# A change to a kernel

A Trainium2 kernel in raw Bass. Each change is traced through the code before it is run; then its result is given, and at the end why.

## The inputs

From the reference program:

~~~python
kernel_name = 'mk_gnn_preln_d4_gnn_r32_c1ab6c'
~~~

The reference program's inputs, by name, type and shape:

~~~text
x: float32 [3125, 128]
src: int32 [103125]
dst: int32 [103125]
edge_type_8: int32 [103125]
L0_gnn_W_root: float32 [128, 128]
L0_gnn_W_rel: float32 [128, 128]
L0_gnn_b_rel: float32 [128]
L0_gnn_gamma: float32 [128]
L0_gnn_beta: float32 [128]
L1_gnn_W_self0: float32 [128, 128]
L1_gnn_W_neigh0: float32 [128, 128]
L1_gnn_b0: float32 [128]
L1_gnn_W_self1: float32 [128, 128]
L1_gnn_W_neigh1: float32 [128, 128]
L1_gnn_b1: float32 [128]
L2_gnn_W_src: float32 [128, 128]
L2_gnn_b_src: float32 [128]
L2_gnn_W_dst: float32 [128, 128]
L2_gnn_b_dst: float32 [128]
L2_gnn_att: float32 [8, 16]
L2_gnn_bias_out: float32 [128]
L2_gnn_ln_gamma: float32 [128]
L2_gnn_ln_beta: float32 [128]
L3_gnn_w1: float32 [8, 128, 128]
L3_gnn_sl1: float32 [128, 128]
L3_gnn_b1: float32 [128]
L3_gnn_w2: float32 [8, 128, 128]
L3_gnn_sl2: float32 [128, 128]
L3_gnn_b2: float32 [128]
~~~

## The kernel

This version passes the check below. Parts that the changes do not touch are left out, as marked.

~~~python
from contextlib import ExitStack
import concourse.bass as bass
from concourse import mybir
F32 = mybir.dt.float32
I32 = mybir.dt.int32
F16 = mybir.dt.float16
B16 = mybir.dt.bfloat16
ALU = mybir.AluOpType
ACT = mybir.ActivationFunctionType
AX = mybir.AxisListType
ENG = mybir.EngineType
P = 128
N = 3125
E = 103125
NT = -(-N // P)
NP = NT * P
LAST = N - (NT - 1) * P
ET = -(-E // P)
U = 13
IT = ET // U
PARTS = ((0, 3), (3, 6), (6, 9), (9, 11), (11, U))
W = 4096 + P
PAIRS = 33
PW = PAIRS * P
PIECES = 2 * ET
PT = U
RING = 3
SEG = 4 * P
R = 8
HEADS = 8
HD = P // HEADS
RW = P + HEADS
NCH = 8
CH = NP // NCH
EPS = 1e-5
BIG = 1e30
STRIDE = 512 - P
BANKS = 8
LAST_TILE = [(E - N + STRIDE * (j + 1) - 1) // P for j in range(BANKS - 1)] + [ET - 1]
LASTFIRST = NP - P
HI = NT
WD = 4
CELLS = HI * WD
KT = 7
STEPS_OF = 19
SLOTS = STEPS_OF + 1
EPOCHS = 84
MOMENTS_FROM, VARIANCE_AT, ROOT_AT, SHIFT_AT, RELU_FROM = 16, 42, 44, 48, 54
STEPS = EPOCHS * STEPS_OF
QUARTER = STEPS // 4
GROUP = 4
WINDOWS = EPOCHS // GROUP
SPANNED = GROUP * STEPS_OF + 1
CHUNK = 112
CHUNKS = 7
DST = CHUNK * WD
BLOCKS = CHUNK * CHUNKS
assert (WINDOWS - 1) * GROUP * STEPS_OF - (ET - 1) >= CHUNK and RELU_FROM + NT <= EPOCHS
assert EPOCHS % GROUP == 0 and STEPS % 4 == 0 and STEPS >= ET + BLOCKS - 1 and KT * P >= BLOCKS
assert BLOCKS * WD >= N and SLOTS % 4 == 0 and SLOTS // 4 * CELLS <= 512
assert PIECES <= PT * P and N + ET + P - 1 <= PW and ET % U == 0 and ET * P >= E and CH * 4 <= 2048
class Lane:
    def __init__(self, eng, sem):
        self.eng, self.sem, self.n = eng, sem, 0
    def after(self, *marks):
        if self.n:
            self.eng.wait_ge(self.sem, self.n)
        for sem, n in marks:
            self.eng.wait_ge(sem, n)
        return self.eng
    def need(self, *marks):
        for sem, n in marks:
            self.eng.wait_ge(sem, n)
        return self.eng
    def did(self, ins):
        ins.then_inc(self.sem, 1)
        self.n += 1
        return (self.sem, self.n)
    def now(self):
        return (self.sem, self.n)
class Dma:
    def __init__(self, sem):
        self.sem, self.n = sem, 0
    def did(self, ins):
        ins.then_inc(self.sem, 16)
        self.n += 16
        return (self.sem, self.n)
    def now(self):
        return (self.sem, self.n)
def build(nc, a, out):
    with ExitStack() as ctx:
        def sem(name):
            return ctx.enter_context(nc.semaphore(name))
        def sb(name, shape, dt=F32):
            return ctx.enter_context(nc.sbuf_tensor(name, shape, dt))
        V = Lane(nc.vector, sem("s_dve"))
        A = Lane(nc.scalar, sem("s_act"))
        T = Lane(nc.tensor, sem("s_pe"))
        G = Lane(nc.gpsimd, sem("s_pool"))
# ... lines 100 to 103 left out
        START = 16
# ... lines 105 to 109 left out
        X = sb("X", [P, NT, P])
        H = sb("H", [P, NT, P])
        trio = sb("trio", [P, 3 * NP])
        HT = trio[:, 0:NP]
# ... lines 114 to 136 left out
        Wt = {n: sb("w_" + n, [P, P]) for n in ("L0_rel", "L0_root", "L1_s0", "L1_n0", "L1_s1", "L1_n1",
                                                "L3_sl1", "L3_sl2")}
        wrel = sb("wrel", [P, R, P])
        bcol = {n: sb("c_" + n, [P, 1]) for n in ("L0_b_rel", "L0_gamma", "L0_beta",
                                                    "L3_b1", "L3_b2")}
# ... lines 142 to 150 left out
        sums = ctx.enter_context(nc.psum_tensor("sums", [P, BANKS * 512], F32))
        pb = [sums[:, i * 512:(i + 1) * 512] for i in range(BANKS)]
        bank = sums[:, :].rearrange("p (j c) -> p j c", c=512)
        def dram(name, shape, dt=F32):
            return nc.dram_tensor(name, shape, dt, kind="Internal").ap()
        adj = dram("adj", [P, (KT * P + SPANNED) * CELLS])
        xs_t, xd_t = dram("xs_t", [NP, RW]), dram("xd_t", [W, RW])
        rel_t = [dram(f"rel_table{j}", [R * NP, P]) for j in (0, 1)]
# ... lines 159 to 173 left out
        def tmp(stack, name, shape, dt=F32):
            return stack.enter_context(nc.sbuf_tensor(name, shape, dt))
# ... lines 176 to 224 left out
        for dst, k in ((Wt["L0_rel"], "L0_gnn_W_rel"), (Wt["L0_root"], "L0_gnn_W_root"),
                       (w_sd[:, 0:P], "L2_gnn_W_src"), (w_sd[:, RW:RW + P], "L2_gnn_W_dst"),
                       (Wt["L3_sl1"], "L3_gnn_sl1"), (Wt["L3_sl2"], "L3_gnn_sl2")):
# ... lines 228 to 234 left out
        for dst, k in ((bfull["L1_b0"], "L1_gnn_b0"), (bfull["L1_b1"], "L1_gnn_b1"),
                       (b_sd[:, 0:P], "L2_gnn_b_src"), (b_sd[:, RW:RW + P], "L2_gnn_b_dst"),
                       (bfull["L2_bias_out"], "L2_gnn_bias_out"), (bfull["L2_ln_gamma"], "L2_gnn_ln_gamma"),
                       (bfull["L2_ln_beta"], "L2_gnn_ln_beta")):
# ... lines 239 to 264 left out
        V.did(V.after().scalar_tensor_tensor(out=starts[:, :], in0=starts[:, :], scalar=float(ET - 1), in1=pid[:, :],
                                             op0=ALU.min, op1=ALU.add))
# ... lines 267 to 275 left out
        def quarters(t):
            return t.rearrange("p (j c) -> p j c", c=QUARTER)
# ... lines 278 to 281 left out
        V.did(V.after().scalar_tensor_tensor(out=digits[:, 0], in0=hi_i[:, 0], scalar=-float(P), in1=srow[:, :, :],
                                             op0=ALU.mult, op1=ALU.add))
# ... lines 284 to 341 left out
        V.did(V.after().scalar_tensor_tensor(out=step, in0=step, scalar=float(512 - SLOTS // 4 * CELLS), in1=jr,
                                             op0=ALU.mult, op1=ALU.add))
# ... lines 344 to 353 left out
        V.did(V.after(dsts).scalar_tensor_tensor(out=quarters(rels), in0=quarters(bs[:, :]), scalar=-float(WD),
                                                 in1=bank[:, 4:8, 0:QUARTER], op0=ALU.mult, op1=ALU.add))
        V.did(V.after().tensor_scalar(inside, rels, 0.0, None, ALU.is_ge))
        V.did(V.after().scalar_tensor_tensor(out=inside, in0=rels, scalar=float(WD), in1=inside,
                                             op0=ALU.is_lt, op1=ALU.mult))
        V.did(V.after(looked).scalar_tensor_tensor(out=quarters(rels), in0=bank[:, 0:4, 0:QUARTER], scalar=float(WD),
                                                   in1=quarters(rels), op0=ALU.mult, op1=ALU.add))
# ... lines 361 to 369 left out
        last_evac = {b: wt_ready for b in (4, 5, 6, 7)}
        rot = [0]
        def groups(per_bank=4):
            for g in range(0, NT, per_bank):
                b = 4 + rot[0] % 4
                rot[0] += 1
                yield b, list(range(g, min(g + per_bank, NT)))
        def turn(src_tiles, evac, *marks):
            T.need(*marks)
            for b, tiles in groups():
                T.need(last_evac[b])
                for j, t in enumerate(tiles):
                    m = T.did(nc.tensor.transpose(pb[b][:, j * P:(j + 1) * P], src_tiles(t), ident[:, :]))
                last_evac[b] = evac(pb[b][:, 0:len(tiles) * P], tiles, m)
        def product(terms, evac, *marks, per_bank=4, width=P):
            T.need(*marks)
            for b, tiles in groups(per_bank):
                T.need(last_evac[b])
                w = width
                for j, t in enumerate(tiles):
                    for n, (lhs, rhs) in enumerate(terms):
                        m = nc.tensor.matmul(pb[b][:, j * w:(j + 1) * w], lhs[:, t * P:(t + 1) * P], rhs,
                                             start=(n == 0), stop=(n == len(terms) - 1))
                    m = T.did(m)
                last_evac[b] = evac(pb[b][:, 0:len(tiles) * w], tiles, m)
        def tiles_of(arr, tiles):
            return arr[:, tiles[0]:tiles[-1] + 1, :].rearrange("p t d -> p (t d)")
        def cols_of(arr, tiles):
            return arr[:, tiles[0] * P:(tiles[-1] + 1) * P]
        def to(dst, view, func=ACT.Copy):
            def evac(ps, tiles, m):
                A.need(m)
                return A.did(nc.scalar.activation(view(dst, tiles), ps, func))
            return evac
        def add_to_x(ps, tiles, m):
            V.after(m)
            xv = tiles_of(X, tiles)
            return V.did(nc.vector.tensor_tensor(xv, xv, ps, ALU.add))
        def plus_row(dst, row, then=None):
            def evac(ps, tiles, m):
                V.after(m)
                w = row.shape[1]
                rb = row[:, :].unsqueeze(1).to_broadcast([P, len(tiles), w])
                m = V.did(nc.vector.tensor_tensor(dst[:, tiles[0]:tiles[-1] + 1, :],
                                                  ps.rearrange("p (t d) -> p t d", d=w), rb, ALU.add))
                return then(tiles, m) if then else m
            return evac
        def plus_own(ps, tiles, m):
            V.after(m)
            m = V.did(nc.vector.tensor_tensor(tiles_of(H, tiles), ps, tiles_of(B1, tiles), ALU.add))
            A.did(A.after(m).activation(tiles_of(H, tiles), tiles_of(H, tiles), ACT.Relu))
            return m
        def tile_moments(src, tiles):
            V.after()
            for t in tiles:
                m = V.did(nc.vector.bn_stats(halves_of[:, t, :], src[:, t, :]))
            return m
        def table_of(function):
            A.did(nc.scalar.activation(spare[:, :], ones[:, 0:1], function))
        def rows_variance(lo, hi):
            (me, se), (mo, so) = ((halves_of[:, lo:hi, j], halves_of[:, lo:hi, j + 1]) for j in (1, 4))
            twice_mean, diff, var = (st[n][:, lo:hi] for n in ("sum", "diff", "var"))
            V.did(V.after().tensor_tensor(diff, me, mo, ALU.subtract))
            V.did(nc.vector.tensor_tensor(var, se, so, ALU.add))
            V.did(nc.vector.tensor_tensor(twice_mean, me, mo, ALU.add))
            V.did(V.after().scalar_tensor_tensor(out=diff, in0=diff, scalar=P / 4.0, in1=diff, op0=ALU.mult, op1=ALU.mult))
            V.did(V.after().tensor_tensor(var, var, diff, ALU.add))
            return V.did(V.after().tensor_scalar(var, var, 1.0 / P, EPS, ALU.mult, ALU.add))
        def rows_shift(lo, hi, *marks):
            V.did(V.after(*marks).reciprocal(st["rstd"][:, lo:hi], st["sd"][:, lo:hi]))
            return V.did(V.after().scalar_tensor_tensor(out=st["shift"][:, lo:hi], in0=st["sum"][:, lo:hi], scalar=-0.5,
                                                        in1=st["rstd"][:, lo:hi], op0=ALU.mult, op1=ALU.mult))
        def join_moments(lo, hi):
            m = rows_variance(lo, hi)
            m = A.did(A.after(m).activation(st["sd"][:, lo:hi], st["var"][:, lo:hi], ACT.Sqrt))
            return rows_shift(lo, hi, m)
        def relu_tiles(tiles):
            for t in tiles:
                m = A.did(nc.scalar.activation(H[:, t, :], X[:, t, :], ACT.Relu, bias=st["shift"][:, t:t + 1],
                                               scale=st["rstd"][:, t:t + 1]))
            return m
        def turn_tiles(tiles, m, on_vector=True):
            b = 4 + rot[0] % 4
            rot[0] += 1
# ... lines 454 to 463 left out
        def relu_and_turn(lo, hi, joined):
            A.need(joined)
            for g in range(lo, hi, 4):
                tiles = list(range(g, min(g + 4, hi)))
                m = turn_tiles(tiles, relu_tiles(tiles))
            return m
        s_tab = Dma(sem("s_tab"))
        def slot(t):
            return (rows if t % (2 * U) < U else win)[:, t % U, :]
        def slot_sem(t):
            return (s_row if t % (2 * U) < U else s_odd)[t % U]
        def round_hots(i):
            return (hot, pbc)[i % 2]
        def zeros_into_banks(start, stop):
            for j in range(BANKS):
                w = 1 if stop else 512
                m = nc.tensor.matmul(pb[j][:, 0:w], zeros[:, 0:P], zeros[:, 0:w], start=start, stop=stop)
            return T.did(m)
        def clear_banks():
            T.need(A.now(), V.now())
            return zeros_into_banks(start=True, stop=False)
        def sum_in_banks(table, index, ready, at_close):
            hots0, summed0 = cnt[hots_n], cnt[summed_n]
            got0 = {s: cnt[s] for s in (*s_row, *s_odd)}
            def gather_rows_of_tiles():
                nc.gpsimd.wait_ge(*tabled)
                nc.gpsimd.wait_ge(*ready)
                for t in range(ET):
                    nc.gpsimd.wait_ge(summed_n, summed0 + max(0, t - 2 * U + 1))
                    nc.gpsimd.indirect_dma_start(
                        slot(t), None, table[:, :],
                        bass.IndirectOffsetOnAxis(ap=index[:, t:t + 1], axis=0)).then_inc(slot_sem(t), 16)
            def compare_rounds():
                nc.vector.wait_ge(summed_n, summed0)
                for i in range(IT):
                    if i > 1:
                        nc.vector.wait_ge(summed_n, summed0 + (i - 1) * U)
                    for k in range(U):
                        t = i * U + k
                        made = nc.vector.tensor_scalar(round_hots(i)[:, k, :], iota[:, :], rel[:, t:t + 1], None,
                                                       ALU.is_equal)
                    made.then_inc(hots_n, 1)
            def places(i):
                return nc.values_load_multi_w_load_instructions(
                    offrow[0:1, i, 0:U], engines=(ENG.PE,), min_val=0, max_val=BANKS * 512 - P,
                    skip_runtime_bounds_check_because="clamped on the chip")[1]
            def add_tiles():
                nc.tensor.wait_ge(*placed)
                place = places(0)
                for i in range(IT):
                    nc.tensor.wait_ge(hots_n, hots0 + i + 1)
                    for k in range(U):
                        t = i * U + k
                        nc.tensor.wait_ge(slot_sem(t), got0[slot_sem(t)] + 16 * (t // (2 * U) + 1))
                        nc.tensor.matmul(sums[:, bass.ds(place[k], P)], slot(t), round_hots(i)[:, k, :],
                                         start=False, stop=False).then_inc(summed_n, 1)
                        if t in LAST_TILE:
                            j = LAST_TILE.index(t)
                            closed = T.did(nc.tensor.matmul(pb[j][:, 0:1], zeros[:, 0:P], zeros[:, 0:1],
                                                            start=False, stop=True))
                            at_close(j, closed, (summed_n, summed0 + t + 1))
                    if i < IT - 1:
# ... lines 526 to 533 left out
        def own_into_banks(w):
            clear_banks()
            for j in range(BANKS):
                lo = j * STRIDE
                n = STRIDE if j < BANKS - 1 else 512
                nc.tensor.matmul(pb[j][:, 0:n], Wt[w][:, :], HT[:, lo:lo + n], start=False, stop=False)
        def fold_bank(j, dst, relu=False, **bias):
            lo, own = j * STRIDE, P if j else 0
            end = STRIDE if j < BANKS - 1 else 512
            plain = ACT.Identity if bias else ACT.Copy
            m = A.did(nc.scalar.activation(dst[:, lo + own:lo + end], pb[j][:, own:end], ACT.Relu if relu else plain, **bias))
            if j < BANKS - 1:
                m = A.did(nc.scalar.activation(dst[:, lo + STRIDE:lo + 512], pb[j][:, STRIDE:512], plain, **bias))
            if j:
                head = dst[:, lo:lo + P]
                m = V.did(V.after(m).tensor_tensor(head, head, pb[j][:, 0:P], ALU.add))
                if relu:
                    m = V.did(V.after().tensor_scalar(head, head, 0.0, None, ALU.max))
            return m
        def tiles_of_bank(j):
            return list(range(3 * j, 3 * j + 3 if j < BANKS - 1 else NT))
        def turn_bank(j, src, folded, add):
            T.need(folded[j])
            tiles = tiles_of_bank(j)
            for i, t in enumerate(tiles):
                m = T.did(nc.tensor.transpose(pb[j][:, i * P:(i + 1) * P], src[:, t * P:(t + 1) * P], ident[:, :]))
            last_evac[j] = add(pb[j][:, 0:len(tiles) * P], tiles, m)
            return tiles
        early.close()
        build = ExitStack()
        filled = [tmp(build, "adj_window", [P, SPANNED * CELLS]), arena[:, 0:SPANNED * CELLS]]
        LO, CELL = P * STEPS_OF // 2, STEPS_OF * CELLS // 2
        hot_lo = [t[:, 0:LO].bitcast(F16).rearrange("p (l k) -> p l k", k=STEPS_OF) for t in (B1T, HT)]
        hot_cell = [B1T[:, LO + j * CELL:LO + (j + 1) * CELL].bitcast(F16).rearrange("p (k c) -> p k c", c=CELLS)
                    for j in (0, 1)]
        G.need(V.now(), T.now(), A.now())
        wiped = [G.did(nc.gpsimd.memset(filled[j][:, SLOTS * CELLS * (1 - j):], 0.0)) for j in (0, 1)]
        ehot_n, estep_n, ebuilt_n, eout_n = sem("s_epoch_hots"), sem("s_epoch_steps"), sem("s_epoch_built"), sem("s_epoch_out")
        s_adj = sem("s_adj_stored")
        root_n = sem("s_first_root")
        s_held = [Dma(sem("s_chunk0")), Dma(sem("s_chunk1"))]
        held = [None, arena[:, :].rearrange("p (b h w) -> p b h w", h=HI, w=WD)]
        first_norm = {}
        def compare_epochs():
            V.after()
            for e in range(EPOCHS):
                if e == 1:
                    V.need(s_seg.now())
                if e == MOMENTS_FROM:
                    V.need(s_x.now())
                if e > 1:
                    nc.vector.wait_ge(estep_n, e - 1)
                nc.vector.tensor_tensor(hot_lo[e % 2][:, :, :], iota_lo[:, :, :],
                                        los[:, e, :].unsqueeze(1).to_broadcast([P, P, STEPS_OF]), ALU.is_equal)
                nc.vector.tensor_tensor(hot_cell[e % 2][:, :, :],
                                        iota_cell[:, :].unsqueeze(1).to_broadcast([P, STEPS_OF, CELLS]),
                                        cells[:, e, :].unsqueeze(2).to_broadcast([P, STEPS_OF, CELLS]),
                                        ALU.is_equal).then_inc(ehot_n, 1)
                if MOMENTS_FROM <= e < MOMENTS_FROM + NT:
                    tile_moments(X, [e - MOMENTS_FROM])
                if e == VARIANCE_AT:
                    first_norm["variance"] = rows_variance(0, NT)
                if e == SHIFT_AT:
                    first_norm["shift"] = rows_shift(0, NT, (root_n, 1))
        def count_edges():
            T.need(stepped, A.now())
            for e in range(EPOCHS):
                half = sums[:, (e % 2) * 2048:(e % 2 + 1) * 2048]
                place = nc.values_load_multi_w_load_instructions(
                    steprow[0:1, e, 0:SLOTS], engines=(ENG.PE,), min_val=0, max_val=(SPANNED - 1) * CELLS,
                    skip_runtime_bounds_check_because="made on the chip from counts")[1]
                place = [nc.s_assert_within(v, 0, 2048 - CELLS, skip_runtime_bounds_check_because="made on the chip")
                         for v in place[:STEPS_OF]] + [place[STEPS_OF]]
                if e > 1:
                    nc.tensor.wait_ge(eout_n, e - 1)
                for j in range(4):
                    nc.tensor.matmul(half[:, j * 512:j * 512 + SLOTS // 4 * CELLS], zeros[:, 0:P],
                                     zeros[:, 0:SLOTS // 4 * CELLS], start=True, stop=False)
                nc.tensor.wait_ge(ehot_n, e + 1)
                for k in range(STEPS_OF):
                    m = nc.tensor.matmul(half[:, bass.ds(place[k], CELLS)], hot_lo[e % 2][:, :, k], hot_cell[e % 2][:, k, :],
                                         start=False, stop=False)
                m.then_inc(estep_n, 1)
                if e:
                    nc.tensor.wait_ge(eout_n, e)
                    nc.tensor.matmul(half[:, 0:CELLS], ident[:, :],
                                     filled[(e - 1) // GROUP % 2][:, bass.ds(place[STEPS_OF], CELLS)],
                                     start=False, stop=False)
                for j in range(4):
                    m = nc.tensor.matmul(half[:, j * 512:j * 512 + 1], zeros[:, 0:P], zeros[:, 0:1], start=False, stop=True)
                m.then_inc(ebuilt_n, 1)
        def move_out():
            A.need(stepped)
            for w in range(WINDOWS):
                at = nc.values_load_multi_w_load_instructions(
                    epochrow[0:1, w, 0:GROUP], engines=(ENG.Activation,), min_val=0,
                    max_val=(SPANNED - SLOTS) * CELLS, skip_runtime_bounds_check_because="made on the chip from counts")[1]
                if w == 0:
                    nc.scalar.wait_ge(*relled)
                elif w == 1:
                    nc.scalar.wait_ge(*wiped[1])
                elif w:
                    nc.scalar.wait_ge(s_adj, 16 * (w - 1))
                for g in range(GROUP):
                    e = w * GROUP + g
                    if e == 1:
                        nc.scalar.wait_ge(*wiped[0])
                    nc.scalar.wait_ge(ebuilt_n, e + 1)
                    if e:
                        nc.scalar.wait_ge(eout_n, e)
                    nc.scalar.activation(
                        filled[w % 2][:, bass.ds(at[g], SLOTS * CELLS)].rearrange("p (a c) -> p a c", a=4),
                        bank[:, (e % 2) * 4:(e % 2) * 4 + 4, 0:SLOTS // 4 * CELLS], ACT.Copy).then_inc(eout_n, 1)
                    if e == ROOT_AT:
                        A.need(first_norm["variance"])
                        nc.scalar.activation(st["sd"][:, :], st["var"][:, :], ACT.Sqrt).then_inc(root_n, 1)
                    if e == RELU_FROM:
                        A.need(first_norm["shift"])
                    if RELU_FROM <= e < RELU_FROM + NT:
                        first_norm["rows"] = relu_tiles([e - RELU_FROM])
        def store_windows():
            nc.sync.wait_ge(*stepped)
            for w in range(WINDOWS):
                first = nc.sync.value_load(windowrow[0:1, w:w + 1], min_val=0, max_val=KT * P * CELLS)
                if w == WINDOWS - 1:
                    nc.sync.wait_ge(s_adj, 16 * w)
                    nc.sync.wait_ge(ebuilt_n, GROUP * w + 1)
                    load_chunk(0, 1)
                nc.sync.wait_ge(eout_n, GROUP * (w + 1))
                if w:
                    nc.sync.wait_ge(s_adj, 16 * w)
                nc.sync.dma_start(adj[:, bass.ds(first, SPANNED * CELLS)], filled[w % 2][:, :]).then_inc(s_adj, 16)
        def load_chunk(c, b, *marks):
            for mark in marks:
                nc.sync.wait_ge(*mark)
            s_held[b].did(nc.sync.dma_start(held[b][:, :, :, :].rearrange("p b h w -> p (b h w)"),
                                            adj[:, c * CHUNK * CELLS:(c + 1) * CHUNK * CELLS]))
        compare_epochs()
        count_edges()
        move_out()
        store_windows()
        T.need((ebuilt_n, EPOCHS), (eout_n, EPOCHS))
        A.need((eout_n, EPOCHS))
        V.need((estep_n, EPOCHS), (eout_n, EPOCHS))
        build.close()
        dense.close()
        dense = ExitStack()
        AT = tmp(dense, "sumsT", [P, NP])
        held[0] = tmp(dense, "adj_chunk", [P, CHUNK, HI, WD])
        dsum = B1T[:, NP - DST:NP].rearrange("p (b w) -> p b w", w=WD)
        nc.sync.wait_ge(s_adj, 16 * WINDOWS)
        nc.sync.wait_ge(eout_n, EPOCHS)
        nc.sync.wait_ge(ehot_n, EPOCHS)
        nc.sync.wait_ge(ebuilt_n, EPOCHS)
        A.need(s_seg.now())
        def aggregate(order, first, tables, drained, evict, beside=None, after=None):
            for n, c in enumerate(order):
                b = (first + n) % 2
                T.need(s_held[b].now(), drained[n % 2])
                ps = pb[n % 2][:, 0:DST]
                for hi in range(HI):
                    m = nc.tensor.matmul(ps.rearrange("p (b w) -> p b w", w=WD), tables[:, hi, :], held[b][:, :, hi, :],
                                         start=(hi == 0), stop=(hi == HI - 1))
                m = T.did(m)
                extra = beside(c, b) if beside else m
                if n + 2 < len(order):
                    load_chunk(order[n + 2], b, m, extra)
                drained[n % 2] = evict(c, ps, m)
                if after:
                    after(n)
            return drained
        def dst_of(t, c):
            return t[:, c * DST:(c + 1) * DST]
        def keep(c, ps, m):
            A.need(m)
            return A.did(nc.scalar.activation(dst_of(AT, c), ps, ACT.Copy))
        def keep_mean(c, ps, m):
            V.need(m)
            return V.did(nc.vector.tensor_tensor(dst_of(AT, c), ps, dst_of(invdeg, c), ALU.mult))
        part = B1T[:, 0:CHUNK // 2 * 12 * WD].rearrange("p (b h w) -> p b h w", h=12, w=WD)
        def degrees(c, b):
# ... lines 715 to 724 left out
            t = T.did(nc.tensor.matmul(pb[2][:, 0:DST], ones[:, :], B1T[:, NP - DST:NP],
                                       start=True, stop=True))
            V.did(V.after(t).tensor_scalar(dst_of(invdeg, c), pb[2][:, 0:DST], 1.0, None, ALU.max))
            V.did(V.after().reciprocal(dst_of(invdeg, c), dst_of(invdeg, c)))
# ... lines 729 to 762 left out
        def places_of(place, firsts):
            V.did(V.after().tensor_scalar(place, firsts, float(STRIDE), None, ALU.is_ge))
            for j in range(2, BANKS):
                V.did(V.after().scalar_tensor_tensor(out=place, in0=firsts, scalar=float(j * STRIDE),
                                                     in1=place, op0=ALU.is_ge, op1=ALU.add))
            V.did(V.after().scalar_tensor_tensor(out=place, in0=place, scalar=float(P),
                                                 in1=firsts, op0=ALU.mult, op1=ALU.add))
            return V.did(V.after().tensor_scalar(place, place, float(BANKS * 512 - P), None, ALU.min))
        def count_tiles(n, g):
            compare = ALU.is_le if n == "begun" else ALU.is_lt
            V.did(V.after().tensor_tensor(under, edge_of[n].unsqueeze(1).to_broadcast([P, 3, ET]),
                                          paircol[:, 3 * g:3 * g + 3].unsqueeze(2).to_broadcast([P, 3, ET]), compare))
            V.did(V.after().tensor_reduce(below[n][:, 3 * g:3 * g + 3], under, AX.X, ALU.add))
        def while_first(n):
            if n == 0:
                index_work()
            elif n < 6:
                count_tiles("begun", 2 * n - 2)
                count_tiles("begun", 2 * n - 1)
        def while_second(n):
            if n == 0:
                count_tiles("begun", 10)
                count_tiles("ended", 10)
            elif n < 6:
                count_tiles("ended", 2 * n - 2)
                count_tiles("ended", 2 * n - 1)
# ... lines 789 to 806 left out
        V.did(V.after().scalar_tensor_tensor(out=bn["shift"][:, :], in0=mean, scalar=-1.0, in1=bn["scale"][:, :],
                                             op0=ALU.mult, op1=ALU.mult))
# ... lines 809 to 846 left out
        def products(tiles, neighbours, own):
            b = 4 + rot[0] % 4
            rot[0] += 1
            T.need(last_evac[b])
            for j, t in enumerate(tiles):
                nc.tensor.matmul(pb[b][:, j * P:(j + 1) * P], AT[:, t * P:(t + 1) * P], Wt[neighbours][:, :],
                                 start=True, stop=False)
                m = T.did(nc.tensor.matmul(pb[b][:, j * P:(j + 1) * P], HT[:, t * P:(t + 1) * P], Wt[own][:, :],
                                           start=False, stop=True))
            return b, m
# ... lines 857 to 872 left out
        def next_rows(tiles, mark):
            T.need(mark)
            b, m = products(tiles, "L1_n1", "L1_s1")
            last_evac[b] = add_to_x(pb[b][:, 0:len(tiles) * P], tiles, m)
            tile_moments(X, tiles)
        def second_products(n):
            kept.append(V.now())
            while_second(n)
            if n:
                next_rows(summed_tiles[n - 1], kept[n - 1])
# ... lines 883 to 892 left out
        HOTS = (RING + 2) * U * RW
# ... lines 894 to 900 left out
        both = work[:, 0:NT * 2 * RW].rearrange("p (t d) -> p t d", d=2 * RW)
        KH = U * HEADS
# ... lines 903 to 954 left out
        V.did(V.after().scalar_tensor_tensor(out=pairrel[:, :], in0=pairrel[:, :], scalar=1.0, in1=whole[:, :],
                                             op0=ALU.add, op1=ALU.mult))
# ... lines 957 to 967 left out
        KEPT = (512 - P) // U
        QUART = U * P // 4
        spread = pb[1][:, 0:QUART]
        rel_halves = rel_tile[0:ET, :].rearrange("t e -> (t e)").rearrange("(q w) -> q w", w=2 * QUART)
        def rel_columns(r):
            n = min(KEPT, IT - r) * U
            return nc.scalar.activation(pb[0][:, 0:n], rel[:, r * U:r * U + n], ACT.Copy)
# ... lines 975 to 987 left out
        STORED = (0, 16, 32, 48, 56, IT)
        NPARTS = len(PARTS)
        def gather_round_rows():
            nc.gpsimd.wait_ge(*tables_stored)
            for r in range(IT):
                if r >= RING:
                    nc.gpsimd.wait_ge(msg_n, r - RING + 1)
                for c, (lo, hi) in enumerate(PARTS):
                    for k in range(lo, hi):
                        t = r * U + k
                        nc.gpsimd.indirect_dma_start(
                            rows[r % RING][:, k * RW:(k + 1) * RW], None, xs_t[:, :],
                            bass.IndirectOffsetOnAxis(ap=srcs[:, t:t + 1], axis=0)).then_inc(s_rows[r % RING][c], 16)
        def load_round(r):
            first = nc.values_load_multi_w_load_instructions(
# ... lines 1003 to 1010 left out
            for k in range(U):
                nc.sync.dma_start(win[r % 2][:, k * RW:(k + 1) * RW], xd_t[bass.ds(first[k], P), :]).then_inc(s_win[r % 2], 16)
            if r > 1:
                nc.sync.wait_ge(flag_n, r - 1)
            nc.sync.dma_start(flags[:, r % 2, :], seg_tile[r * U:(r + 1) * U, :]).then_inc(s_flag[r % 2], 16)
        def store_ends(lo, hi):
            nc.sync.wait_ge(alpha_n, hi)
            for h in range(HEADS):
                s_ends.did(nc.sync.dma_start(piece_t[h, lo * U:hi * U, :].rearrange("(i k) s -> k i s", k=U),
                                             ends[h * U:(h + 1) * U, lo:hi, :]))
        def feed_rounds():
            nc.sync.wait_ge(*s_seg.now())
            nc.sync.wait_ge(*tables_stored)
            for r in range(IT):
                load_round(r)
                if r - 1 in STORED[1:-1]:
                    store_ends(STORED[STORED.index(r - 1) - 1], r - 1)
            store_ends(STORED[-2], IT)
# ... lines 1029 to 1044 left out
        def turn_alphas(r):
            nc.tensor.wait_ge(alpha_n, r + 1)
            nc.tensor.transpose(pb[4][:, P:P + KH], alpha[:, :], ident[0:KH, 0:KH]).then_inc(bt_n, 1)
        def spread_rels(r, j):
            q = 2 * r + j // 2
            if j % 2 == 0:
                nc.tensor.wait_ge(s_relrow[q % 3], 16 * (q // 3 + 1))
            if r or j:
                nc.tensor.wait_ge(hotT_n, 4 * r + j)
            nc.tensor.matmul(spread, onerow[:, :], relrow[:, q % 3, j % 2 * QUART:(j % 2 + 1) * QUART],
                             start=True, stop=True).then_inc(spread_n, 1)
        def spread_flags(r):
            nc.tensor.wait_ge(s_flag[r % 2], 16 * (r // 2 + 1))
            nc.tensor.matmul(pb[5][0:KH, 0:SEG], heads[:, :, :].rearrange("k h j -> k (h j)"), flags[:, r % 2, :],
                             start=True, stop=True).then_inc(flag_n, 1)
        def turn_logits(r):
            nc.tensor.wait_ge(lg_n, NPARTS * (r + 1))
            nc.tensor.matmul(pb[4][0:KH, 0:P], line[:, :], ident[:, :], start=True, stop=False)
            nc.tensor.matmul(pb[4][0:KH, 0:P], lgs[:, :], ident[:, :], start=False, stop=True).then_inc(lt_n, 1)
        def add_edges():
            T.need(reled, wiped)
# ... lines 1066 to 1100 left out
        def sum_messages(r, c):
            q = NPARTS * r + c
            if c == 0:
                nc.tensor.wait_ge(hot_n, r + 1)
                nc.tensor.wait_ge(msg_n, r + 1)
            if q > 1:
                nc.tensor.wait_ge(out_n, (q - 2) // NPARTS * U + PARTS[(q - 2) % NPARTS][1])
            lo, hi = PARTS[c]
            for k in range(lo, hi):
                m = nc.tensor.matmul(pb[6 + q % 2][:, (k - lo) * P:(k - lo + 1) * P], msg[:, k * P:(k + 1) * P],
                                     hot[r % 2][:, k * P:(k + 1) * P], start=True, stop=True)
            m.then_inc(num_n, 1)
        def positive_part(r, c):
            lo, hi = PARTS[c]
            q = NPARTS * r + c
            nc.scalar.wait_ge(edge_n, q + 1)
            if r:
                nc.scalar.wait_ge(lg_n, q - NPARTS + 1)
            ev = pb[2 + q % 2][:, 0:(hi - lo) * RW].rearrange("p (k d) -> p k d", d=RW)
            nc.scalar.activation(line[:, :].rearrange("p (h k) -> p k h", k=U)[:, lo:hi, :], ev[:, :, P:RW], ACT.Copy)
            nc.scalar.activation(rl[:, c, 0:(hi - lo) * P].rearrange("p (k d) -> p k d", d=P), ev[:, :, 0:P],
                                 ACT.Relu, scale=0.8).then_inc(rl_n, 1)
        def put_sums(r, c, at):
            lo, hi = PARTS[c]
            q = NPARTS * r + c
            nc.scalar.wait_ge(num_n, q + 1)
            for k in range(lo, hi):
                if r or k:
                    nc.scalar.wait_ge(out_n, r * U + k)
                nc.scalar.activation(pairs[:, bass.ds(at[k], P)], pb[6 + q % 2][:, (k - lo) * P:(k - lo + 1) * P],
                                     ACT.Copy).then_inc(out_n, 1)
        def move_rounds():
            A.need(wiped)
            positive_part(0, 0)
            positive_part(0, 1)
            for r in range(IT + 1):
# ... lines 1137 to 1140 left out
                if r < IT:
                    nc.scalar.wait_ge(flag_n, r + 1)
                    nc.scalar.activation(firsts[:, :], pb[5][0:KH, 0:P], ACT.Copy).then_inc(first_n, 1)
                    for c in range(2, NPARTS):
                        positive_part(r, c)
# ... lines 1146 to 1164 left out
        def turned_hots(r, j):
            nc.vector.wait_ge(spread_n, 4 * r + j + 1)
            if r > 1 and j == 0:
                nc.vector.wait_ge(edge_n, NPARTS * (r - 1))
            nc.vector.tensor_scalar(hotT[r % 2][:, j * QUART:(j + 1) * QUART], spread, paircol[:, 0:1], None,
                                    ALU.is_equal).then_inc(hotT_n, 1)
# ... lines 1171 to 1183 left out
        def messages(r):
            nc.vector.wait_ge(bt_n, r + 1)
            av = pb[4][:, P:P + KH].rearrange("p (h k) -> p k h", k=U).unsqueeze(3).to_broadcast([P, U, HEADS, HD])
            nc.vector.tensor_tensor(msg.rearrange("p (k h c) -> p k h c", h=HEADS, c=HD),
                                    rows[r % RING].rearrange("p (k d) -> p k d", d=RW)[:, :, 0:P]
                                    .rearrange("p k (h c) -> p k h c", c=HD),
                                    av, ALU.mult).then_inc(msg_n, 1)
# ... lines 1191 to 1273 left out
        def halves(v):
            return v.rearrange("h (t s) -> h t s", s=2)
# ... lines 1276 to 1337 left out
        closed = zeros_into_banks(start=False, stop=True)
        def add_to_h(ps, tiles, m):
            V.after(m)
            hv = tiles_of(H, tiles)
            return V.did(nc.vector.tensor_tensor(hv, hv, ps, ALU.add))
        A.need(closed)
        folded = []
        for j in range(BANKS + 2):
            if j < BANKS:
                folded.append(fold_bank(j, HT))
            if j > 1:
                tile_moments(H, turn_bank(j - 2, HT, folded, add_to_h))
        table_of(ACT.Sqrt)
        A.need(join_moments(0, NT))
        table_of(ACT.Gelu)
        def normed_rows(tiles):
            for t in tiles:
                m = A.did(nc.scalar.activation(H[:, t, :], H[:, t, :], ACT.Identity, bias=st["shift"][:, t:t + 1],
                                               scale=st["rstd"][:, t:t + 1]))
            return m
        def gamma_and_beta(tiles, normed):
            hv = H[:, tiles[0]:tiles[-1] + 1, :]
            gamma, beta = (bfull[n][:, :].unsqueeze(1).to_broadcast([P, len(tiles), P])
                           for n in ("L2_ln_gamma", "L2_ln_beta"))
            m = V.did(V.need(normed).tensor_tensor(hv, hv, gamma, ALU.mult))
            return G.did(G.need(m).tensor_tensor(hv, hv, beta, ALU.add))
        def plus_gelu(tiles, gelued):
            xv = tiles_of(X, tiles)
            V.did(V.need(gelued).tensor_tensor(xv, xv, tiles_of(H, tiles), ALU.add))
            tile_moments(X, tiles)
        fours = [list(range(g, min(g + 4, NT))) for g in range(0, NT, 4)]
        normed, gelued = [normed_rows(fours[0])], []
        for n, tiles in enumerate(fours):
            shaped = gamma_and_beta(tiles, normed[n])
            if n + 1 < len(fours):
                normed.append(normed_rows(fours[n + 1]))
            A.need(shaped)
# ... lines 1375 to 1380 left out
        def scaled_rows(tiles):
            V.after()
            for t in tiles:
                m = V.did(nc.vector.tensor_scalar(H[:, t, :], X[:, t, :], st["rstd"][:, t:t + 1], st["shift"][:, t:t + 1],
                                                  ALU.mult, ALU.add))
            return m
        def relu_columns(n):
            b = 4 + n % 4
            T.need(scaled[n], last_evac[b])
            for j, t in enumerate(fours[n]):
                m = T.did(nc.tensor.transpose(pb[b][:, j * P:(j + 1) * P], H[:, t, :], ident[:, :]))
            A.need(m)
            last_evac[b] = A.did(nc.scalar.activation(cols_of(HT, fours[n]), pb[b][:, 0:len(fours[n]) * P], ACT.Relu))
            turned.append(last_evac[b])
        turned, scaled = [], []
        for n in (0, 1):
# ... lines 1397 to 1399 left out
        def columns_turned(t):
            T.need(turned[t // 4])
            if t % 4 == 0 and t // 4 + 2 < len(fours):
                relu_columns(t // 4 + 2)
                if t // 4 + 3 < len(fours):
                    scaled.append(scaled_rows(fours[t // 4 + 3]))
        attend.close()
        buffers = sb("edge_buffers", [P, 4, U, P])
        rows, hot, win, pbc = (buffers[:, j] for j in range(4))
        stages = sb("table_stages", [P, 4, R, P])
        stage = [stages[:, j] for j in range(4)]
        s_rt = [Dma(sem(f"s_rtab{j}")) for j in range(len(stage))]
        wload = s_par.now()
        def table_rows(t, table, pair):
            sl = t % len(stage)
            for half in (0, 1):
                b = 2 * pair + half
                T.need(last_evac[b])
                m = T.did(nc.tensor.matmul(pb[b][:, :], HT[:, t * P:(t + 1) * P],
                                           wrel[:, 4 * half:4 * half + 4, :].rearrange("d r e -> d (r e)"),
                                           start=True, stop=True))
                dst = stage[sl][:, 4 * half:4 * half + 4, :].rearrange("p r e -> p (r e)")
                if half == 0:
                    A.need(m, s_rt[sl].now())
                    last_evac[b] = ma = A.did(nc.scalar.activation(dst, pb[b][:, :], ACT.Copy))
                else:
                    V.need(m, s_rt[sl].now())
                    last_evac[b] = mv = V.did(nc.vector.tensor_copy(dst, pb[b][:, :]))
            nc.sync.wait_ge(*ma)
            nc.sync.wait_ge(*mv)
            s_rt[sl].did(nc.sync.dma_start(table.rearrange("(t p r) e -> t p r e", r=R, p=P)[t], stage[sl]))
        def tables_ready():
            for s in s_rt[1:]:
                nc.gpsimd.wait_ge(*s.now())
            return s_rt[0].now()
        T.need(wload)
        for t in range(NT):
            columns_turned(t)
            table_rows(t, rel_t[0], t % 2)
        ready = tables_ready()
        wused = T.now()
        nc.sync.wait_ge(*wused)
        w2 = s_par.did(nc.sync.dma_start(wrel[:, :, :], a["L3_gnn_w2"].rearrange("r d e -> d r e")))
        own_into_banks("L3_sl1")
        folded = []
        def second_tables(j, closed, summed):
            A.need(closed, summed)
            V.need(summed)
            folded.append(fold_bank(j, HT, relu=True, bias=bcol["L3_b1"][:, 0:1]))
            if j < 4:
                last_evac[j] = folded[j]
            if j == 1:
                T.need(w2)
            for i in {0: (), BANKS - 1: (j - 1, j)}.get(j, (j - 1,)):
                T.need(folded[i])
                for t in tiles_of_bank(i):
                    table_rows(t, rel_t[1], 0 if t < 9 else t % 2)
        sum_in_banks(rel_t[0], relidx, ready, second_tables)
        ready = tables_ready()
        own_into_banks("L3_sl2")
        s_out = Dma(sem("s_out"))
        ended = []
        def last_rows(j, closed, summed):
            A.need(closed, summed)
            V.need(summed)
            ended.append(fold_bank(j, B1T, relu=True, bias=bcol["L3_b2"][:, 0:1]))
            for i in {0: (), BANKS - 1: (j - 1, j)}.get(j, (j - 1,)):
                turn_bank(i, B1T, ended, add_to_x)
                if i in (2, 5, 7):
                    lo, hi = {2: (0, 9), 5: (9, 18), 7: (18, NT - 1)}[i]
                    nc.sync.wait_ge(*last_evac[i])
                    s_out.did(nc.sync.dma_start(out[lo * P:hi * P, :].rearrange("(t p) d -> p t d", p=P), X[:, lo:hi, :]))
        sum_in_banks(rel_t[1], relidx, ready, last_rows)
        s_out.did(nc.sync.dma_start(out[(NT - 1) * P:N, :], X[0:LAST, NT - 1, :]))
        nc.sync.wait_ge(*s_out.now())
def kernel(**inputs):
    import numpy as np
    import concourse.bacc as bacc
    from concourse.bass_utils import run_bass_kernel_spmd
    pad = ET * P - E
    src, dst, typ = (np.ascontiguousarray(inputs[n]) for n in ("src", "dst", "edge_type_8"))
    src = np.concatenate([src, np.zeros(pad, src.dtype)])
    typ = np.concatenate([typ, np.zeros(pad, typ.dtype)])
    dst = np.concatenate([dst, np.full(pad, N, dst.dtype)])
    end = np.full(1, -1, dst.dtype)
    def by_tile(v, fill):
        return np.concatenate([v, np.full((KT * P - ET) * P, fill, v.dtype)]).reshape(KT, P, P).transpose(1, 0, 2)
    pieces = np.stack([dst[::P], dst[P - 1::P]], axis=1).reshape(PIECES)
    arrays = {
        "src_col": src.reshape(ET, P).T, "type_col": typ.reshape(ET, P).T, "dst_col": dst.reshape(ET, P).T,
        "dst_first": dst[::P][None, :], "dst_last": dst[P - 1::P][None, :],
        "src_rows": by_tile(src, 0), "dst_rows": by_tile(dst, N),
        "next_rows": by_tile(np.concatenate([dst[1:], dst[-1:]]), N),
        "piece_dst": np.concatenate([end, pieces, end])[None, :],
        "piece_col": np.concatenate([pieces, np.full(PT * P - PIECES, N, dst.dtype)]).reshape(PT, P).T,
    }
    for n, v in inputs.items():
        if n not in ("src", "dst", "edge_type_8"):
            arrays[n] = v
    arrays = {n: np.ascontiguousarray(v) for n, v in arrays.items()}
    nc = bacc.Bacc("TRN2", target_bir_lowering=False, num_devices=1)
    aps = {n: nc.dram_tensor("in_" + n, v.shape, mybir.dt.from_np(v.dtype), kind="ExternalInput").ap()
           for n, v in arrays.items()}
    out = nc.dram_tensor("out", (N, P), F32, kind="ExternalOutput").ap()
# ... lines 1504 to 1507 left out
~~~

## The check

Each version is built for the chip and then run in the instruction-level simulator with its race detector on. The run must end, and the outputs must be finite and agree with the reference within bounds. A version can fail by a data race, a semaphore race, a deadlock, NaN or inf, wrong values, a read of memory that it has not written, or a refusal by the build. The simulator fills memory that was never written with NaN and refuses most reads of bytes that still belong to an earlier tile.

## Change 1, to the kernel above

~~~diff
--- before.py
+++ after.py
@@ -1428,6 +1428,29 @@
             nc.sync.wait_ge(*ma)
             nc.sync.wait_ge(*mv)
             s_rt[sl].did(nc.sync.dma_start(table.rearrange("(t p r) e -> t p r e", r=R, p=P)[t], stage[sl]))
+        def rows_of_first_bank(table):
+            halved = [last_evac[0], last_evac[0]]
+            for t in tiles_of_bank(0):
+                sl = t % len(stage)
+                stored = s_rt[sl].now()
+                for q in range(4):
+                    T.need(halved[q % 2])
+                    ps = pb[0][:, q % 2 * 256:(q % 2 + 1) * 256]
+                    m = T.did(nc.tensor.matmul(ps, HT[:, t * P:(t + 1) * P],
+                                               wrel[:, 2 * q:2 * q + 2, :].rearrange("d r e -> d (r e)"),
+                                               start=True, stop=True))
+                    dst = stage[sl][:, 2 * q:2 * q + 2, :].rearrange("p r e -> p (r e)")
+                    if q % 2 == 0:
+                        A.need(m, stored)
+                        halved[0] = A.did(nc.scalar.activation(dst, ps, ACT.Copy))
+                    else:
+                        V.need(m, stored)
+                        halved[1] = V.did(nc.vector.tensor_copy(dst, ps))
+                nc.sync.wait_ge(*halved[0])
+                nc.sync.wait_ge(*halved[1])
+                s_rt[sl].did(nc.sync.dma_start(table.rearrange("(t p r) e -> t p r e", r=R, p=P)[t], stage[sl]))
+            T.need(halved[0], halved[1])
+            last_evac[0] = halved[1]
         def tables_ready():
             for s in s_rt[1:]:
                 nc.gpsimd.wait_ge(*s.now())
@@ -1448,9 +1471,10 @@
             folded.append(fold_bank(j, HT, relu=True, bias=bcol["L3_b1"][:, 0:1]))
             if j < 4:
                 last_evac[j] = folded[j]
-            if j == 1:
-                T.need(w2)
-            for i in {0: (), BANKS - 1: (j - 1, j)}.get(j, (j - 1,)):
+            if j == 0:
+                T.need(w2, folded[0])
+                rows_of_first_bank(rel_t[1])
+            for i in {0: (), 1: (), BANKS - 1: (j - 1, j)}.get(j, (j - 1,)):
                 T.need(folded[i])
                 for t in tiles_of_bank(i):
                     table_rows(t, rel_t[1], 0 if t < 9 else t % 2)
~~~

### Trace

1. Hunks in order.
 - Hunk 1 adds `rows_of_first_bank(table)`. It covers tiles 0, 1, 2, the four `stage` slots with `s_rt`, `wrel`, `HT`, and PSUM bank 0 as columns 0:256 and 256:512. It uses lanes T, A, V and the sync queue.
 - Hunk 2 moves `T.need(w2)` from j == 1 to j == 0, together with a wait on `folded[0]`. It calls the new function at j == 0, and bank 1's turn gets `()`, so tiles 0..2 are not made twice.

2. Which tiles are made, and are any lost? `tiles_of_bank(0)` is [0, 1, 2]. After the change, j=0 gives tiles 0..2 and j=1 gives none. Then j=2 gives bank 1 (tiles 3..5), and so on to j=7, which gives banks 6 and 7. The before version made tiles 0..2 at j=1. Coverage is complete.

3. Are columns 0:384 of `HT` final at j=0? `fold_bank(0, HT, relu=True, ...)` has lo=0, own=0, end=384. Its first activation writes `HT[:, 0:384]` with Relu, and its second writes 384:512 with Identity. Tiles 0..2 read 0:384 only. The later head add of bank 1 starts at lo=384. `folded[0]` is the count after the second activation, and `T.need(w2, folded[0])` covers both writes. This closes.

4. Is `wrel` loaded? `w2` comes from the sync queue after `wused`, T's count once the first tables are done, and before `own_into_banks`. That DMA waits for nothing later, so the earlier wait cannot form a cycle. It waits on the full count, which the Trainium skill (DMA: Bandwidth & Descriptors) gives as the sign that all data has landed.

5. Could T now wait for V while V's queue waits for T? V's copies at j=0 may stand behind every compare. LAST_TILE[0] = (103125 - 3125 + 384 - 1) // 128 = 100383 // 128 = 784. ET = 806 and IT = 62, so 784 lies in round 60 (780..792). The last compare, i=61, waits for summed0 + 60*13 = summed0 + 780. By the close at tile 784, T has issued 785 increments and `summed` asks for the same 785, so V can finish its compares even if all are queued first. The call order of the three helpers lies in left-out lines, but this count closes the doubt for the all-first order. After its first wait, on `tabled`, the gather queue waits only on `summed_n` and DMA completions, and it reads `rel_t[0]`, not the new `rel_t[1]`. No cycle is found here.

6. Stage slots. Tile t uses sl = t for t = 0, 1, 2. `stored = s_rt[sl].now()` is the mark of the slot's last store from the first table. A and V both wait for it before they write. q=0 and q=2 write relations 0:2 and 4:6 on A, while q=1 and q=3 write 2:4 and 6:8 on V. At the end `halved[0]` is A's q=2 mark and `halved[1]` is V's q=3 mark, and each lane count covers its earlier copies. Sync waits for both before the store. All eight relations are written, and nothing stale is stored.

7. Shapes. `wrel[:, 2q:2q+2, :]` is 2*128 = 256 columns and `ps` is 256 fp32 = 1 KiB, inside one 2 KiB bank. The destination is 256 columns. No operand is illegal. Each matmul is a whole group with `start=True`. By the Trainium skill (PSUM — Partial Sum Buffer), that start clears the bits of the whole bank but leaves the data, so q=1 does not destroy the values of q=0. The accumulation rule is met.

8. Bank 0 across engines, tile 0. `halved = [last_evac[0], last_evac[0]]`, and since j < 4 has set `last_evac[0] = folded[0]`, both entries are `folded[0]`, call it A count a.
 - q=0: T waits for a and writes `pb[0][:, 0:256]`, with mark m0. A waits for m0 and reads `pb[0][:, 0:256]`, with mark a+1.
 - q=1: `T.need(halved[1])` is again a, already met. T writes `pb[0][:, 256:512]`. Nothing makes this write wait for A's read at a+1.
 Question: does anything else order them? T's stream holds only `T.need(halved[q % 2])` between the two matmuls. A's wait is on m0, not on q=1's mark. The read of columns 0:256 and the write of columns 256:512 are therefore unordered.

9. Does the disjoint column range save it? The same PSUM page says a TensorE write and a ScalarE or VectorE access to one bank × quadrant at once raise `PSUM_COLLISION`, disjoint columns included, and that PSUM must be guarded by bank and quadrant, not by address. Both ranges are bytes 0..1023 and 1024..2047 of bank 0, on all 128 partitions. The suspicion holds.

10. The remaining trips.
 - q=1: V waits for q=1's T mark only and reads 256:512, while A may still read 0:256. That ACT-against-DVE pair in one bank has no order either.
 - q=2: T waits for a+1 and writes 0:256, while V may still read 256:512.
 - q=3: T waits for V's q=1 copy and writes 256:512, while A reads 0:256 for q=2.
 - Tile 1, q=0 waits for A's q=2 mark only, while V may still read q=3's half. Tile 2 repeats this.
 The ping-pong exists to overlap these accesses, so the pairs are exposed in every tile. V may be late behind compares, but the q=0 read against the q=1 write does not depend on V at all.

11. The contrast with `table_rows`: there half 0 uses bank 2*pair and half 1 uses bank 2*pair+1, so T fills one bank while A reads another. `fold_bank` also keeps A and V apart in one bank by `V.after(m)`. The new function has no such separation.

12. The exit: `T.need(halved[0], halved[1])` and `last_evac[0] = halved[1]` drain both readers before later `table_rows` calls write bank 0. That closing wait stands after the three tiles and orders nothing inside them.

13. Weighing. Values, coverage, waits on DMA and progress all close. The first fault met is tile 0, q=1: T's write to the upper half of bank 0 has no order against A's read of the lower half. The other pairs follow from the same split. The forecast is a race report for a PSUM bank conflict, with no deadlock or wrong value before it.

Verdict before the run: it fails with a data race (chance of passing: 8 in 100).

### Result

The version failed with a data race.

~~~text
PsumBankConflict: PSUM bank conflict (core 0): Activation READ(sums) and the earlier PE WRITE(sums) both use PSUM bank 0, partitions 0-31, and nothing orders them: the earlier instruction is PE instruction #6724 and engine Activation is only synchronized with PE instructions through #6723.
Prior Instruction I-54271 :  PE Matmult wait:S[s_act]>=227 out=[dt.float32@sums_set+256:[[4096, 128], [1, 256]]] in=[dt.float32@wrel_set+256:[[1024, 128], [1, 256]], dt.float32@trio_set:[[9600, 128], [1, 128]]] start_tensor_calc=True stop_tensor_calc=True tile_size=(128, 128) tile_position=(0, 0)  update:S[s_pe]++1
Current Instruction I-54269 : ACT Activation wait:S[s_rtab0]>=112 out=[dt.float32@table_stages_set:[[4096, 128], [1, 256]]] in=[dt.float32@sums_set:[[4096, 128], [1, 256]], 0, 1, 0] func=ActivationFunctionType.Copy  update:S[s_act]++1
~~~

## Trying a fix

Step 8 found this: I-54271, PE #6724, writes `sums+256` behind only `s_act>=227`, the fold's mark, while I-54269 reads columns 0:256, synchronised only through #6723. Each half must wait for both readers; bank 0 alone is closed at j == 0, so serialising it keeps the early tiles.

~~~diff
--- before.py
+++ after.py
@@ -1435,5 +1435,5 @@
                 stored = s_rt[sl].now()
                 for q in range(4):
-                    T.need(halved[q % 2])
+                    T.need(*halved)
                     ps = pb[0][:, q % 2 * 256:(q % 2 + 1) * 256]
                     m = T.did(nc.tensor.matmul(ps, HT[:, t * P:(t + 1) * P],
~~~

Every matmul now waits for the latest A and V copies, and each copy waits for its own matmul, so bank 0 has one user at a time across quarters and tiles. The added waits name copies already issued. V's last compare needs summed0 + 780 against 785 reached, so progress should hold. A race hidden behind the first report, in the left-out lines or in the stores, is the remaining risk and looks small. Chance of passing: 90 in 100.

The patched version passed the check.

The run confirms that waiting for both readers clears the report and uncovers no other failure; the patched version was not run on a chip. The patch cures the fault and keeps the early tiles, `rows_of_first_bank` and the half-bank split. It gives up the overlap of one half's matmul with the other half's read. The try's sentence that each half must wait for both readers is stricter than needed: a wait for the most recent reader alone would give the same order, as earlier copies are already behind it.

## Why change 1 failed

The rule that decides the case is in the Trainium skill (PSUM — Partial Sum Buffer): two engines on one bank × quadrant must be ordered, even at disjoint columns. Before the change, `table_rows` gave each half its own bank, and `T.need(last_evac[b])` held each write until that bank's last reader was done.

A chip would be exposed too: when such accesses overlap, the page reports status 1004 and mostly wrong data for colliding readers.

The trace in hindsight. The forecast was right. Step 8 decided it by following `halved[1]` to `folded[0]` and finding no wait on A's q=0 read; step 9 supplied the bank rule. Both hold, and the message names exactly that pair. One detail in step 1 is loose: the new function touches stage slots 0, 1 and 2, as step 6 says, not all four. In step 10, "only" is loose too: V's q=1 copy also waits for `stored`, as step 6 says, but that store mark gives no order against A's q=0 read.

Step 5 rests partly on left-out lines: the order of the helper calls and what `tabled` stands for are not printed. The patched version keeps the failing version's waits, adds stricter ones on T and still runs to its end, which supports the finding that there is no cycle.

Step 10's further pairs follow from the code but are not named by the message. In the patched version `T.need(*halved)` orders them all, across the quarters and from tile to tile, and the check passes.

To carry over. When one PSUM bank is split into halves that are written and evacuated in alternation, check that each TensorE write waits for the reader of the other half too, and that the two readers, if they are on different engines, are ordered with each other, because the guard must cover bank × quadrant and not columns.
